# A change to a kernel

A Trainium2 kernel in raw Bass. Each change is traced through the code before it is run; then its result is given, and at the end why.

## The inputs

From the reference program:

~~~python
kernel_name = 'mk_perceiver_d4_seqx_r8_1b890d'
~~~

The reference program's inputs, by name, type and shape:

~~~text
x: float32 [1, 64, 128]
ctx_768: float32 [1, 6272, 96]
mask_BxS_bf1: bool [1, 64]
mask_BxS2_bf1: bool [1, 6272]
L0_xattn_Wq: float32 [128, 128]
L0_xattn_bq: float32 [128]
L0_xattn_Wk: float32 [96, 128]
L0_xattn_bk: float32 [128]
L0_xattn_Wv: float32 [96, 128]
L0_xattn_bv: float32 [128]
L0_xattn_Wo: float32 [128, 128]
L0_xattn_bo: float32 [128]
L0_xattn_ln_gamma: float32 [128]
L0_xattn_ln_beta: float32 [128]
L0_attn_ln0_g: float32 [128]
L0_attn_ln0_b: float32 [128]
L0_attn_ln1_g: float32 [128]
L0_attn_ln1_b: float32 [128]
L0_attn_time_decay: float32 [128]
L0_attn_time_first: float32 [128]
L0_attn_tm_k: float32 [128]
L0_attn_tm_v: float32 [128]
L0_attn_tm_r: float32 [128]
L0_attn_Wk: float32 [128, 128]
L0_attn_Wv: float32 [128, 128]
L0_attn_Wr: float32 [128, 128]
L0_attn_Wo: float32 [128, 128]
L0_attn_cm_k: float32 [128]
L0_attn_cm_r: float32 [128]
L0_attn_Wck: float32 [128, 512]
L0_attn_Wcv: float32 [512, 128]
L0_attn_Wcr: float32 [128, 128]
L0_ffn_w_router: float32 [128, 8]
L0_ffn_w1: float32 [8, 128, 512]
L0_ffn_b1: float32 [8, 512]
L0_ffn_w2: float32 [8, 512, 128]
L0_ffn_b2: float32 [8, 128]
L1_xattn_Wq: float32 [128, 128]
L1_xattn_bq: float32 [128]
L1_xattn_Wk: float32 [128, 96]
L1_xattn_bk: float32 [128]
L1_xattn_Wv: float32 [128, 96]
L1_xattn_bv: float32 [128]
L1_xattn_Wo: float32 [128, 128]
L1_xattn_bo: float32 [128]
L1_attn_w_qkv: float32 [128, 192]
L1_attn_w_o: float32 [128, 128]
L1_ffn_clip_x: float32 [1]
L1_ffn_clip_down: float32 [1]
L1_ffn_w_gate: float32 [352, 128]
L1_ffn_w_up: float32 [352, 128]
L1_ffn_w_down: float32 [128, 352]
L2_xattn_Wq: float32 [128, 128]
L2_xattn_Wk: float32 [96, 128]
L2_xattn_Wv: float32 [96, 128]
L2_xattn_W_film_in: float32 [128, 256]
L2_xattn_b_film_in: float32 [256]
L2_xattn_W_film_out: float32 [128, 256]
L2_xattn_b_film_out: float32 [256]
L2_xattn_g_norm_in: float32 [128]
L2_xattn_b_norm_in: float32 [128]
L2_xattn_g_norm_out: float32 [128]
L2_xattn_b_norm_out: float32 [128]
L2_xattn_g_ffn: float32 [128]
L2_xattn_b_ffn: float32 [128]
L2_xattn_W1: float32 [128, 512]
L2_xattn_b1: float32 [512]
L2_xattn_W2: float32 [512, 128]
L2_xattn_b2: float32 [128]
L2_xattn_log_dt: float32 [128]
L2_xattn_A_re: float32 [128, 64]
L2_xattn_A_im: float32 [128, 64]
L2_xattn_C_re: float32 [128, 64]
L2_xattn_C_im: float32 [128, 64]
L2_xattn_D_skip: float32 [128]
L2_xattn_mod_gate: float32 []
L2_attn_w_q: float32 [128, 128]
L2_attn_b_q: float32 [128]
L2_attn_w_k: float32 [128, 128]
L2_attn_b_k: float32 [128]
L2_attn_w_v: float32 [128, 128]
L2_attn_b_v: float32 [128]
L2_attn_w_o: float32 [128, 128]
L2_attn_b_o: float32 [128]
L2_ffn_in_proj_w: float32 [384, 128]
L2_ffn_in_proj_b: float32 [384]
L2_ffn_out_proj_w: float32 [128, 128]
L2_ffn_out_proj_b: float32 [128]
L2_ffn_ln1_g: float32 [128]
L2_ffn_ln1_b: float32 [128]
L2_ffn_ln2_g: float32 [128]
L2_ffn_ln2_b: float32 [128]
L2_ffn_w_group: float32 [128, 4]
L2_ffn_b_group: float32 [4]
L2_ffn_w_expert: float32 [4, 128, 2]
L2_ffn_b_expert: float32 [4, 2]
L2_ffn_w1: float32 [8, 128, 256]
L2_ffn_b1: float32 [8, 256]
L2_ffn_w2: float32 [8, 256, 128]
L2_ffn_b2: float32 [8, 128]
L3_xattn_Wq: float32 [128, 128]
L3_xattn_bq: float32 [128]
L3_xattn_Wkv: float32 [256, 96]
L3_xattn_bkv: float32 [256]
L3_xattn_Wo: float32 [128, 128]
L3_xattn_bo: float32 [128]
L3_attn_w_dec_attn: float32 [128, 128]
L3_attn_w_out: float32 [128, 256]
L3_attn_b_out: float32 [128]
L3_ffn_Wfc_s: float32 [128, 512]
L3_ffn_bfc_s: float32 [512]
L3_ffn_Wproj_s: float32 [512, 128]
L3_ffn_bproj_s: float32 [128]
L3_ffn_Wr: float32 [128, 8]
L3_ffn_Wfc: float32 [8, 128, 512]
L3_ffn_bfc: float32 [8, 512]
L3_ffn_Wproj: float32 [8, 512, 128]
L3_ffn_bproj: float32 [8, 128]
~~~

## The kernel

This version passes the check below. Parts that the changes do not touch are left out, as marked.

~~~python
from contextlib import ExitStack
from itertools import count, islice
import concourse.bass as bass
from concourse import mybir
import numpy as np
F32 = mybir.dt.float32
BF16 = mybir.dt.bfloat16
F16 = mybir.dt.float16
I32 = mybir.dt.int32
U8 = mybir.dt.uint8
ACT = mybir.ActivationFunctionType
ALU = mybir.AluOpType
# ... lines 13 to 19 left out
KEYS = 6272
# ... lines 21 to 24 left out
SUPER = 896
SUPERS = KEYS // SUPER
# ... lines 27 to 93 left out
    return sum(cols for _, _, cols in PACKS[pack])
# ... lines 95 to 123 left out
class Memory:
    def __init__(self, nc, ctx, dram):
# ... lines 126 to 138 left out
        self.ctx_top = sb("ctx_top", [CTX + 1, SUPERS + 1])
# ... lines 140 to 174 left out
        at, _, cols = column("rows", name)
# ... lines 176 to 200 left out
    for _ in range(count):
        mem.nc.tensor.matmul(mem.psum[:, 2, 0:512], mem.ones[:, :], spread(mem.ones[:, :], 1, [128, 4, 128]),
                             start=True, stop=True)
def pool_value_ones(mem, event):
    pool = mem.nc.gpsimd
    mem.pool_step(pool.memset(mem.values[:, KT_TILES * TILE_VALUES:], 0.0))
    pool.memset(mem.value_pairs[:, :, 2 * DH:PAIR], 1.0).then_inc(event, 1)
class EarlyValues:
    def __init__(self, mem, pack):
        self.mem, self.pack = mem, pack
        self.projected, self.copied = mem.sem(f"{pack}_early_projected"), mem.sem(f"{pack}_early_copied")
        self.units_projected = self.units_copied = 0
    def tiles(self, unit):
        first = unit // 2 * TPS + unit % 2 * 4
        tiles = range(first, first + (3 if unit % 2 else 4))
        return tiles, self.mem.psum[:, 5 + unit % 2, 0:len(tiles) * C]
    def pe(self, pe, count):
        for unit in range(self.units_projected, self.units_projected + count):
            tiles, bank = self.tiles(unit)
            if unit == 0:
                pe.wait_ge(self.mem.loaded[self.pack], 16)
                pe.wait_ge(self.mem.ones_row, 2)
            if unit >= 2:
                pe.wait_ge(self.copied, unit - 1)
            for i, t in enumerate(tiles):
                last = self.mem.nc.tensor.matmul(
                    bank[:, i * C:(i + 1) * C], self.mem.ctx_t[0:CTX + 1, t * 128:(t + 1) * 128],
                    self.mem.w(self.pack, "Wv"), start=True, stop=True)
            last.then_inc(self.projected, 1)
        self.units_projected += count
    def act(self, act, count):
        for unit in range(self.units_copied, self.units_copied + count):
            tiles, bank = self.tiles(unit)
            act.wait_ge(self.projected, unit + 1)
            self.mem.nc.scalar.activation(
                self.mem.value_pairs[:, tiles[0] * PAIRS:(tiles[-1] + 1) * PAIRS, 0:2 * DH],
                bank.rearrange("p (n r) -> p n r", r=2 * DH), ACT.Identity).then_inc(self.copied, 1)
        self.units_copied += count
def load_pack(mem, sp, pack):
    sp.dma_start(mem.packs[pack][:, :], mem.dram[pack]).then_inc(mem.loaded[pack], 16)
def load_later(mem, sp):
    for pack in ["l0a", "l0f"]:
        load_pack(mem, sp, pack)
    sp.dma_start(mem.experts[:, 0:width("experts0")], mem.dram["experts0"]).then_inc(mem.loaded["experts0"], 16)
    for pack in ["l1x", "l1a", "l1f", "l3f"]:
        load_pack(mem, sp, pack)
def stage_load(mem):
    nc, dram = mem.nc, mem.dram
    constants_set = mem.sem("constants_set")
    with nc.Block(no_gpsimd_drain=True) as block:
        @block.sync
        def _(sp):
            sp.dma_start(mem.x[:, :], dram["x"]).then_inc(mem.loaded["x"], 16)
            sp.dma_start(mem.packs["l0x"][:, 0:3 * C], dram["l0x"][:, 0:3 * C]).then_inc(mem.loaded["l0x"], 16)
            sp.dma_start(mem.packs["consts"][:, 0:CONSTS_FIRST], dram["consts"][:, 0:CONSTS_FIRST])\
                .then_inc(mem.loaded["consts_first"], 16)
            sp.dma_start(mem.rows[:, 0:C], dram["rows"][:, 0:C].to_broadcast([T, C]))\
                .then_inc(mem.loaded["rows_first"], 16)
            load_context(mem, sp)
        @block.vector
        def _(dve):
            nc.vector.memset(mem.ones[:, :], 1.0).then_inc(constants_set, 1)
            nc.vector.memset(mem.minus_half[:, :], -0.5).then_inc(constants_set, 1)
            ones_row(mem, nc.vector, 0)
            dve.wait_ge(constants_set, 2)
        @block.gpsimd
        def _(pool):
            ones_row(mem, nc.gpsimd, 1)
        @block.tensor
        def _(pe):
            pe.wait_ge(constants_set, 1)
            warm(mem, pe, WARMING)
def stage_first_attention(mem):
    nc = mem.nc
    pe_done, act_done, dve_done, pool_done = mem.pe_done, mem.act_done, mem.dve_done, mem.pool_done
    step = mem.dve_step
    pack = "l0x"
    ps = mem.psum
    ident = mem.w("consts", "ident")
    four_heads = mem.w("consts", "four_heads")
    NUMERATOR_BANK, DEN_BANK, Y_BANK, O_BANK = 1, 2, 0, 3
    RING, PROBS = 2, 4
# ... lines 283 to 289 stand in the diff
    act_done.stage("Q_stack")
    pe_done.stage("xnT", "Qp", "QT", "key_bound", "own", "projected")
    dve_done.stage("var", "xn", "xnT", "q_sum", "Qn", "QT", "Q_parts", "bounds", "key_gain", "weighed",
                   "OT", "out_var", "x")
    pool_done.stage("rstd", "q_rsqrt", "out_rstd")
    def sem(name):
        return mem.sem(f"{pack}_{name}")
    keys_projected, high_ready, low_ready = sem("keys_projected"), sem("high_ready"), sem("low_ready")
    stacked = [sem(f"stacked{b}") for b in range(len(BATCHES))]
    rows_ready, turned, queries_stacked, first_stacked = (
        sem("rows_ready"), sem("turned"), sem("queries_stacked"), sem("first_stacked"))
    def stacked_with(u):
        return stacked[next(b for b, (lo, hi) in enumerate(BATCHES) if lo <= u < hi)], 16 * len(OF_SYNC[0] if u == 0 else blocks)
    values_projected, values_copied = sem("values_projected"), sem("values_copied")
    scores_ready, probs_ready = sem("scores_ready"), sem("probs_ready")
    pv_done = sem("pv_done")
    squares_ready, norms_ready = sem("squares_ready"), sem("norms_ready")
    key_rsqrt_ready, scales_ready = sem("key_rsqrt_ready"), sem("scales_ready")
    def tiles_of(u):
        return slice(u * TPS, (u + 1) * TPS)
    stack = mem.wide[:, :].bitcast(F16).rearrange("p (u g k) -> p u g k", u=SUPERS, g=G)
    parts_of_keys = mem.experts[:, 0:KEYS].bitcast(F16).rearrange("p (u n k) -> p u n k", u=SUPERS, n=2)
    probs = mem.ring[:, 0:PROBS * H * T].rearrange("p (b n) -> p b n", b=PROBS)
    wo_halves = mem.w(pack, "Wo").rearrange("p (b n) -> p b n", b=2)
    own_head = mem.w("consts", "own_head").rearrange("p (a n) -> p a n", a=2)
    own_sum = mem.w("consts", "own_sum").rearrange("p (a n) -> p a n", a=2)
    with ExitStack() as local:
        def sb(name, shape, dt=F32):
            return local.enter_context(nc.sbuf_tensor(f"{pack}_{name}", shape, dt))
        keys_abs = sb("keys_abs", [CTX + 1, C])
        key_gain, exp_gain = sb("key_gain", [C, 1]), sb("exp_gain", [C, 1])
        bound, power, inverse = sb("bound", [C, 1]), sb("power", [C, 1]), sb("inverse", [C, 1])
        zeros16 = sb("zeros16", [1, 4 * T], BF16)
        xnT = sb("xnT", [C, T])
        QT = sb("QT", [C, T])
        Qbd = sb("Qbd", [C, HG, T])
        Q_high, Q_low = sb("Q_high", [C, HG * T], F16), sb("Q_low", [C, HG * T], F16)
        Q_stack = sb("Q_stack", [C, G, HG * T], F16)
        OT = sb("OT", [C, 2, T])
        weighed, rden = sb("weighed", [C, 2, 2, T]), sb("rden", [C, 2, T])
        residual = sb("residual", [T, C])
        Qp, Qn, sq = sb("Qp", [T, C]), sb("Qn", [T, C]), sb("sq", [T, C])
        q_sum, q_rsqrt = sb("q_sum", [T, 1]), sb("q_rsqrt", [T, 1])
        squares = mem.experts[:, KEYS:KEYS + 2 * SUPER].rearrange("p (n k) -> p n k", n=2)
        norm_rows = mem.experts[0:64, KEYS + 2 * SUPER:KEYS + 2 * SUPER + 512]            .rearrange("q (p t) -> q p t", t=4)
        key_sums, key_scale = sb("key_sums", [128, KT_TILES]), sb("key_scale", [128, KT_TILES])
        z, zn = sb("z", [T, C]), sb("zn", [T, C])
        with nc.Block(no_gpsimd_drain=True) as block:
            @block.sync
            def _(sp):
                sp.dma_start(mem.packs["consts"][:, CONSTS_FIRST:], mem.dram["consts"][:, CONSTS_FIRST:])\
                    .then_inc(mem.loaded["consts"], 16)
                sp.dma_start(mem.rows[:, C:], mem.dram["rows"][:, C:].to_broadcast([T, width("rows") - C]))\
                    .then_inc(mem.loaded["rows"], 16)
                sp.dma_start(mem.mask8[:, :], mem.dram["context_mask"]).then_inc(mem.loaded["mask"], 16)
                sp.dma_start(mem.packs["l0x"][:, 3 * C:], mem.dram["l0x"][:, 3 * C:])\
                    .then_inc(mem.loaded["l0x_rest"], 16)
                def turn_norms(u):
                    sp.wait_ge(rows_ready, u + 1)
                    for quarter, first, tiles in [(0, 0, 4), (1, 4, 3)]:
                        sp.dma_start(key_sums[:, u * TPS + first:u * TPS + first + tiles],
                                     norm_rows[32 * quarter:32 * quarter + 1, :, 0:tiles]).then_inc(turned, 16)
                def stack_keys(b):
                    lo, hi = BATCHES[b]
                    sp.wait_ge(high_ready, 2 * hi)
                    sp.wait_ge(low_ready, 2 * hi)
                    for g, block_row in OF_SYNC[b]:
                        sp.dma_start(stack[32 * block_row:32 * block_row + 32, lo:hi, g, :],
                                     parts_of_keys[32 * g:32 * g + 32, lo:hi, block_row % 2, :]).then_inc(stacked[b], 16)
                sp.wait_ge(*dve_done.at("Q_parts"))
                for g in range(G):
                    for block_row in range(2):
                        sp.dma_start(Q_stack[32 * block_row:32 * block_row + 32, g, :], Q_high[32 * g:32 * g + 32, :])\
                            .then_inc(queries_stacked, 16)
                turn_norms(0)
                stack_keys(0)
                turn_norms(1)
# ... lines 367 to 378 stand in the diff
                sp.wait_ge(turned, 32 * SUPERS)
                sp.wait_ge(norms_ready, SUPERS)
                load_later(mem, sp)
            @block.tensor
            def _(pe):
                def keys(n):
                    if n >= 2:
                        pe.wait_ge(low_ready, n - 1)
                        pe.wait_ge(squares_ready, n - 1)
                    nc.tensor.matmul(ps[:, 1 + n % 2, 0:HALF], mem.w(pack, "Wk"),
                                     mem.ctx_t[0:CTX + 1, n * HALF:(n + 1) * HALF], start=True, stop=True)\
                        .then_inc(keys_projected, 1)
                def values(u):
                    if u >= 2:
                        pe.wait_ge(values_copied, u - 1)
                    for j in range(TPS):
                        key = u * SUPER + j * 128
                        last = nc.tensor.matmul(ps[:, 4 + 2 * (u % 2) + j // 4, (j % 4) * C:(j % 4 + 1) * C],
                                                mem.ctx_t[0:CTX + 1, key:key + 128], mem.w(pack, "Wv"),
                                                start=True, stop=True)
                    last.then_inc(values_projected, 1)
                def norms(u):
                    pe.wait_ge(squares_ready, 2 * u + 2)
                    if u:
                        pe.wait_ge(rows_ready, u)
                    for quarter, first, tiles in [(0, 0, 4), (1, 4, 3)]:
                        last = nc.tensor.matmul(ps[32 * quarter:32 * quarter + 32, 0, 0:128 * tiles], mem.ones[:, 0:32],
                                                squares[:, u % 2, 128 * first:128 * (first + tiles)],
                                                start=True, stop=True)
                    last.then_inc(norms_ready, 1)
                warm(mem, pe, 2)
                pe.wait_ge(mem.loaded["consts_first"], 16)
                pe.wait_ge(*dve_done.at("xn"))
                nc.tensor.transpose(ps[0:C, 3, 0:T], mem.xn[:, :], ident[0:T, 0:T]).then_inc(*pe_done.mark("xnT"))
                pe.wait_ge(mem.loaded[pack], 16)
                pe.wait_ge(mem.ones_row, 2)
                pe.wait_ge(mem.loaded["ctx0"], 16)
                values(0)
                pe.wait_ge(*dve_done.at("xnT"))
                nc.tensor.matmul(ps[0:T, 3, 192:320], xnT[:, :], mem.w(pack, "Wq"), start=True, stop=True)\
                    .then_inc(*pe_done.mark("Qp"))
                values(1)
                pe.wait_ge(mem.loaded["ctx1"], 16)
                values(2)
                pe.wait_ge(*dve_done.at("Qn"))
                nc.tensor.transpose(ps[0:C, 3, 320:384], Qn[:, :], ident[0:T, 0:T]).then_inc(*pe_done.mark("QT"))
                keys(0)
                keys(1)
                values(3)
                norms(0)
                pe.wait_ge(mem.loaded["ctx2"], 16)
                values(4)
                pe.wait_ge(*dve_done.at("bounds"))
                nc.tensor.matmul(ps[:, 3, 64:192], mem.ones[0:CTX + 1, :], keys_abs[:, :], start=True, stop=True)\
                    .then_inc(*pe_done.mark("key_bound"))
                values(5)
                pe.wait_ge(mem.loaded["ctx3"], 16)
                values(6)
                keys(2)
                keys(3)
                norms(1)
                keys(4)
                pe.wait_ge(*act_done.at("Q_stack"))
                pe.wait_ge(queries_stacked, 16 * 2 * G)
                pe.wait_ge(values_copied, SUPERS)
                pe.wait_ge(mem.value_ones, 1)
                def scores(t):
                    u, j, pair = t // TPS, t % TPS, 2 * (t % RING)
                    pe.wait_ge(*stacked_with(u))
                    if t >= RING:
                        pe.wait_ge(probs_ready, t - RING + 1)
                    for g in range(G):
                        last = nc.tensor.matmul(ps[:, 4 + pair + g // 2, (g % 2) * 256:(g % 2 + 1) * 256],
                                                stack[0:STACK, u, g, j * 128:(j + 1) * 128],
                                                Q_stack[0:STACK, g, :], start=True, stop=True)
                    last.then_inc(scores_ready, 1)
                def weigh(t):
                    pe.wait_ge(probs_ready, t + 1)
                    for pair in range(PAIRS):
                        quarter, half, at = pair % 4, pair // 4, t * TILE_VALUES + pair * PAIR
# ... lines 459 to 463 left out
                def prepare(t):
                    for tile in (t, t + 1):
                        u, j = tile // TPS, tile % TPS
                        if j == 0 and u + 2 < SUPERS:
                            norms(u + 2)
                        if j in (2, 4) and u + AHEAD < SUPERS:
# ... lines 470 to 501 left out
            def _(act):
# ... lines 503 to 538 left out
                for t in range(KT_TILES):
# ... lines 540 to 550 left out
                    if j in (3, 5) and u + AHEAD < SUPERS:
                        square(2 * (u + AHEAD) + j // 4)
            @block.gpsimd
            def _(pool):
# ... lines 555 to 565 left out
                for u in range(SUPERS):
# ... lines 567 to 571 left out
            def _(dve):
# ... lines 573 to 636 left out
                step(v.tensor_reduce(mem.ctx_top[:, SUPERS:SUPERS + 1], mem.ctx_top[:, 0:SUPERS], AX_X, ALU.max))
                v.tensor_scalar(keys_abs[:, :], keys_abs[:, :], mem.ctx_top[:, SUPERS:SUPERS + 1], None, ALU.mult)\
# ... lines 639 to 661 left out
                for u in range(2, SUPERS):
# ... lines 663 to 732 left out
def stage_long_attention(mem, level):
# ... lines 734 to 743 left out
    HALVES = 2 * SUPERS
    STACK = 98
    BATCHES = [(0, 2), (2, 4), (4, 6), (6, 7)]
# ... lines 747 to 761 left out
    order += [p for u in range(2, SUPERS) for p in [("V", u), ("K", 2 * u), ("K", 2 * u + 1)]]
# ... lines 763 to 773 left out
    stacked = [sem(f"stacked{b}") for b in range(len(BATCHES))]
# ... lines 775 to 783 left out
    def stacked_with(u):
        return stacked[next(b for b, (lo, hi) in enumerate(BATCHES) if lo <= u < hi)], 16 * PER_BATCH
# ... lines 786 to 789 left out
    stack = mem.wide[:, :].bitcast(F16).rearrange("p (u g k) -> p u g k", u=SUPERS, g=G)
    parts_of_keys = mem.experts[:, 0:KEYS].bitcast(F16).rearrange("p (u n k) -> p u n k", u=SUPERS, n=2)
# ... lines 792 to 798 left out
    with ExitStack() as local:
# ... lines 800 to 826 left out
        with nc.Block(no_gpsimd_drain=True) as block:
            @block.sync
            def _(sp):
                for b, (lo, hi) in enumerate(BATCHES):
# ... lines 831 to 847 left out
            def _(pe):
# ... lines 849 to 880 left out
                nc.tensor.matmul(ps[:, 0, 320:321], keys_abs[:, :], mem.ctx_top[:, SUPERS:SUPERS + 1],
# ... lines 882 to 900 left out
                if ready < SUPERS:
                    pe.wait_ge(values_copied, SUPERS - ready)
# ... lines 903 to 2237 left out
def stage_topk_attention(mem):
# ... lines 2239 to 2265 left out
    with ExitStack() as local:
        def sb(name, shape, dt=F32):
            return local.enter_context(nc.sbuf_tensor("l2x_" + name, shape, dt))
        S = mem.wide[:, :].rearrange("p (r k) -> p r k", r=R)
        left = mem.values[:, 0:KEYS]
        ctx_tiles = mem.ring[:, :]
        zeros16 = sb("zeros16", [1, CHUNK], BF16)
        refuse = sb("refuse", [128, 128], BF16)
        not_chosen = mem.ring[:, 0:KEYS // 2].bitcast(BF16)
        token8 = sb("token8", [C, T], U8)
        token_mask = sb("token_mask", [C, T])
        zT, QT, Qbd = sb("zT", [C, T]), sb("QT", [C, T]), sb("Qbd", [C, H2, T])
        Q_ctx = sb("Q_ctx", [CTX + 2, H2 * T])
        state_kernel = StateKernel(mem, sb)
        candidates = sb("candidates", [128, CHUNKS, 8])
        best, best_exp = sb("best", [128, TOPK // 8, 8]), sb("best_exp", [128, TOPK // 8, 8])
        minus_max = sb("minus_max", [128, R])
        total, inverse = sb("total", [128, R]), sb("inverse", [128, R])
        pick = sb("pick", [128, R, 2 * T])
        turnedT = mem.values[:, 0:KT_TILES * T].rearrange("p (n t) -> p n t", t=T)
        pooled, pooledT, contextT = sb("pooled", [2 * T, CTX]), sb("pooledT", [CTX, T]), sb("contextT", [C, T])
        a, aT = sb("a", [T, C]), sb("aT", [C, T])
        spare = mem.experts[:, StateKernel.COLUMNS:]
        film, pre, hidden = (spare[:, n * 4 * T:(n + 1) * 4 * T].rearrange("p (n t) -> p n t", t=T) for n in range(3))
        padded = spare[:, 12 * T:14 * T - 1]
        products = mem.values[:, 0:T * T].rearrange("p (t l) -> p t l", l=T)
        mixed = sb("mixed", [C, T])
        x_mid, h, hT = sb("x_mid", [T, C]), sb("h", [T, C]), spare[:, 14 * T:15 * T]
        out = a
        with nc.Block(no_gpsimd_drain=True) as block:
            @block.sync
            def _(sp):
                for name in ["l2a", "l2f", "l3a"]:
                    load_pack(mem, sp, name)
                sp.dma_start(token8[:, :], mem.dram["token_mask"].to_broadcast([C, T])).then_inc(masks_loaded, 16)
                sp.wait_ge(remade, CHUNKS)
                sp.dma_start(ctx_tiles, mem.dram["ctx_tiles"]).then_inc(tiles_loaded, 16)
                sp.wait_ge(tiles_loaded, 16)
            @block.tensor
            def _(pe):
                def keep_on(count):
                    for _ in range(count):
                        nc.tensor.matmul(ps[:, 3, :], mem.ones[0:CTX + 1, :], mem.ctx_t[0:CTX + 1, 0:CHUNK],
                                         start=True, stop=True)
                keep_on(3)
                pe.wait_ge(*dve_done.at("z"))
                pe.wait_ge(mem.loaded["l2x"], 16)
                nc.tensor.transpose(ps[0:C, 0, 0:T], mem.xn[:, :], ident[0:T, 0:T]).then_inc(*pe_done.mark("zT"))
                pe.wait_ge(*dve_done.at("zT"))
                nc.tensor.matmul(ps[0:C, 0, 128:192], w("Wq"), zT[:, :], start=True, stop=True)\
                    .then_inc(*pe_done.mark("QT"))
                keep_on(1)
                pe.wait_ge(*dve_done.at("Qbd"))
                nc.tensor.matmul(ps[0:CTX, 0, 256:512], w("WkT"), Qbd[:, :, :], start=True, stop=True)\
                    .then_inc(*pe_done.mark("Q_ctx"))
                keep_on(1)
                pe.wait_ge(*dve_done.at("Q_ctx"))
                pe.wait_ge(mem.loaded["mask"], 32)
                for r in range(R):
                    for c in range(CHUNKS):
                        lo, hi = chunk_keys(c)
                        n = r * CHUNKS + c
                        if n >= 4:
                            pe.wait_ge(scores_copied, n - 3)
                        bank = ps[:, 4 + n % 4, 0:hi - lo]
                        nc.tensor.matmul(bank, Q_ctx[:, 128 * r:128 * r + 128], mem.ctx_t[:, lo:hi],
                                         start=True, stop=True).then_inc(scores_ready, 1)
                pe.wait_ge(*dve_done.at("a"))
                nc.tensor.transpose(ps[0:C, 0, 64:128], a[:, :], ident[0:T, 0:T]).then_inc(*pe_done.mark("aT"))
                pe.wait_ge(scores_copied, R * CHUNKS)
                for c in range(CHUNKS):
                    lo, hi = chunk_keys(c)
                    if c >= 4:
                        pe.wait_ge(weighed, c - 3)
                    pe.wait_ge(masked, next(n for n, (_, end) in enumerate(MASK_PIECES, 1) if c < end))
                    bank = ps[:, 4 + c % 4, 0:hi - lo]
                    nc.tensor.matmul(bank, refuse[:, :], not_chosen[:, lo:hi], start=True, stop=False)
                    nc.tensor.matmul(bank, Q_ctx[:, 0:128], mem.ctx_t[:, lo:hi], start=False, stop=True)\
                        .then_inc(remade, 1)
                pe.wait_ge(weighed, CHUNKS)
                for b in range(BLOCKS):
                    nc.tensor.matmul(ps[:, 1 + b, :], zeros16[:, 0:128], zeros16[:, :], start=True, stop=False)
# ... lines 2348 to 2354 stand in the diff
                    for t in range(KT_TILES):
                        at = t % TPB
                        if at == 0 and r == R - 1:
                            pe.wait_ge(kept, t // TPB + 1)
                        last = nc.tensor.matmul(ps[:, 1 + t // TPB, at * T:(at + 2) * T],
                                                S[:, r, t * 128:(t + 1) * 128], pick[:, r, :],
                                                start=False,
                                                stop=r == R - 1 and at == TPB - 1)
                        if r == R - 1 and at == TPB - 1:
                            last.then_inc(turned, 1)
                pe.wait_ge(tiles_loaded, 16)
                for t in range(KT_TILES):
                    if t % TPB == 0:
                        pe.wait_ge(turned_copied, t // TPB + 1)
                    side = slice((t % 2) * T, (t % 2 + 1) * T)
                    last = nc.tensor.matmul(ps[side, 0, 0:CTX], turnedT[:, t, :],
                                            ctx_tiles[:, t * CTX:(t + 1) * CTX],
                                            start=t < 2, stop=t >= KT_TILES - 2)
                last.then_inc(*pe_done.mark("pooled"))
                pe.wait_ge(*dve_done.at("pooled"))
                nc.tensor.matmul(ps[0:CTX, 1, 0:T], pooled[:, :], mem.w("consts", "both_halves"), start=True,
                                 stop=True)\
                    .then_inc(*pe_done.mark("pooledT"))
                pe.wait_ge(*dve_done.at("pooledT"))
                nc.tensor.matmul(ps[0:C, 0, 0:T], w("Wv"), pooledT[:, :], start=True, stop=True)\
                    .then_inc(*pe_done.mark("contextT"))
                pe.wait_ge(*dve_done.at("contextT"))
                for n in range(4):
                    half = slice((n % 2) * C, (n % 2 + 1) * C)
                    last = nc.tensor.matmul(ps[0:C, 4, n * T:(n + 1) * T],
                                            w(["W_film_in", "W_film_out"][n // 2])[:, half], contextT[:, :],
                                            start=True, stop=True)
                last.then_inc(*pe_done.mark("film"))
                pe.wait_ge(*dve_done.at("film_out"))
                nc.tensor.transpose(ps[0:T, 6, 0:C], mixed[:, :], ident).then_inc(*pe_done.mark("mixed"))
                pe.wait_ge(*dve_done.at("h"))
                nc.tensor.transpose(ps[0:C, 0, 0:T], h[:, :], ident[0:T, 0:T]).then_inc(*pe_done.mark("hT"))
                pe.wait_ge(*dve_done.at("hT"))
                for n in range(HID // C):
                    last = nc.tensor.matmul(ps[0:C, 1, n * T:(n + 1) * T], w("W1")[:, n * C:(n + 1) * C],
                                            hT[:, :], start=True, stop=True)
                last.then_inc(*pe_done.mark("hidden"))
                pe.wait_ge(*act_done.at("hidden"))
                for n in range(HID // C):
                    last = nc.tensor.matmul(ps[0:T, 2, 0:C], hidden[:, n, :], w("W2")[:, n * C:(n + 1) * C],
                                            start=n == 0, stop=n == HID // C - 1)
                last.then_inc(*pe_done.mark("out"))
            @block.scalar
            def _(act):
                for n in range(R * CHUNKS):
                    lo, hi = chunk_keys(n % CHUNKS)
                    act.wait_ge(scores_ready, n + 1)
                    nc.scalar.activation(S[:, n // CHUNKS, lo:hi], ps[:, 4 + n % 4, 0:hi - lo], ACT.Identity)\
                        .then_inc(scores_copied, 1)
                state_kernel.act(act)
                for r in range(R):
                    if r == R - 1:
                        act.wait_ge(*dve_done.at(f"max{r}"))
                        nc.scalar.activation(S[:, r, :], S[:, r, :], ACT.Exp, bias=minus_max[:, r:r + 1])\
                            .then_inc(*act_done.mark(f"exp{r}"))
                    act.wait_ge(*dve_done.at(f"best{r}"))
                    nc.scalar.activation(best_exp[:, :, :], best[:, :, :], ACT.Exp, bias=minus_max[:, r:r + 1],
                                         accum_out=total[:, r:r + 1]).then_inc(*act_done.mark(f"total{r}"))
                    if r == 0:
                        act.wait_ge(*dve_done.at("left0"))
                        act.wait_ge(*dve_done.at("refuse"))
                        for first, end in MASK_PIECES:
                            keys = slice(chunk_keys(first)[0], chunk_keys(end - 1)[1])
                            ins = nc.scalar.activation(not_chosen[:, keys], left[:, keys], ACT.Relu,
                                                       bias=mem.ones[:, 0:1], scale=2.0 ** -126)
                            ins.then_inc(masked, 1)
                        for c in range(CHUNKS):
                            lo, hi = chunk_keys(c)
                            act.wait_ge(remade, c + 1)
                            nc.scalar.activation(S[:, 0, lo:hi], ps[:, 4 + c % 4, 0:hi - lo], ACT.Exp,
                                                 bias=minus_max[:, 0:1]).then_inc(weighed, 1)
                for b in range(BLOCKS):
                    lo, hi = b * TPB, min(KT_TILES, (b + 1) * TPB)
                    act.wait_ge(turned, b + 1)
                    nc.scalar.activation(turnedT[:, lo:hi, :],
# ... lines 2435 to 2622 left out
def layouts(a):
# ... lines 2624 to 2709 left out
    out["bias_rows"] = np.full((2, SUPERS, G, SUPER), BIAS_ROW, np.float16)
# ... lines 2711 to 2725 left out
~~~

## The check

Each version is built for the chip and then run in the instruction-level simulator with its race detector on. The run must end, and the outputs must be finite and agree with the reference within bounds. A version can fail by a data race, a semaphore race, a deadlock, NaN or inf, wrong values, a read of memory that it has not written, or a refusal by the build. The simulator fills memory that was never written with NaN and refuses most reads of bytes that still belong to an earlier tile.

## Change 1, to the kernel above

~~~diff
--- before.py
+++ after.py
@@ -283,7 +283,7 @@
     HALVES = 2 * SUPERS
     STACK = 96
     AHEAD = 3
-    BATCHES = [(0, 1), (1, 3), (3, 4), (4, 5), (5, 7)]
+    BATCHES = [(u, u + 1) for u in range(SUPERS)]
     blocks = [(g, block_row) for g in range(G) for block_row in range(3)]
     OF_POOL = [(g, 2) for g in range(2)]
     OF_SYNC = [[block for block in blocks if b or block not in OF_POOL] for b in range(len(BATCHES))]
@@ -367,12 +367,9 @@
                 stack_keys(1)
                 turn_norms(2)
                 stack_keys(2)
-                turn_norms(3)
-                stack_keys(3)
-                turn_norms(4)
-                turn_norms(5)
-                stack_keys(4)
-                turn_norms(6)
+                for u in range(3, SUPERS):
+                    stack_keys(u)
+                    turn_norms(u)
                 for lo, _ in BATCHES:
                     sp.wait_ge(*stacked_with(lo))
                 sp.wait_ge(first_stacked, 16 * len(OF_POOL))
@@ -2348,7 +2345,7 @@
                 for r in range(R):
                     if r == R - 1:
                         pe.wait_ge(*dve_done.at(f"best{r}"))
-                        for _ in range(10):
+                        for _ in range(6):
                             nc.tensor.matmul(ps[:, 0, :], mem.ones[0:CTX + 1, :], mem.ctx_t[0:CTX + 1, 0:CHUNK],
                                              start=True, stop=True)
                     pe.wait_ge(*dve_done.at(f"picks{r}"))
~~~

### Trace

1. The diff, hunk by hunk.
 - Hunk 1 alters `BATCHES` in `stage_first_attention`: five batches become seven, one per unit u = 0..6. It touches the length of `OF_SYNC`, the semaphores `stacked{b}`, the `lo:hi` range of each stacking DMA, and `stacked_with`.
 - Hunk 2 alters the SP order after `stack_keys(2)`: `stack_keys(u)` then `turn_norms(u)` for u = 3..6. It touches `stack` (in `mem.wide`), `parts_of_keys` (in `mem.experts`), `key_sums`, and the waits on `high_ready`, `low_ready` and `rows_ready`.
 - Hunk 3 cuts a loop of filler matmuls in `stage_topk_attention` from 10 to 6. It touches PSUM bank 0 and no semaphore.

2. Batch arithmetic. `SUPERS = KEYS // SUPER` = 6272 // 896 = 7, so the list is (0,1), (1,2), ..., (6,7). It covers every unit once. `stacked` gets seven semaphores, indices 0..6. The SP calls are `stack_keys(0)`, `(1)`, `(2)`, then `(3)`..`(6)`: every index once, none out of range. The turns are 0, 1, 2, 3..6, each once.

3. Do the increments match what PE waits for? The DMAs read slices `32 * g:32 * g + 32` of 128 partitions, so G is taken as 4 and `blocks` has 12 entries. `OF_POOL` holds 2, so `OF_SYNC[0]` has 10 and `OF_SYNC[b]`, b >= 1, has 12. For u = 0, `stacked_with` gives (`stacked[0]`, 160): 10 DMAs times 16. For u = 3 it gives (`stacked[3]`, 192): 12 times 16. For u = 6 it gives (`stacked[6]`, 192). Each wait equals the total of its semaphore, so no partial mixture of increments can meet it. The Trainium skill's DMA page says only the full 16 per DMA means that all data landed; the total demands all of them.

4. Does a batch read key parts before they exist? `stack_keys(b)` waits `high_ready` and `low_ready` for `2 * hi`. Unit 1 now waits 4 and reads `lo:hi` = 1:2, halves 2 and 3. Unit 2 waits 6, unit 5 waits 12, unit 6 waits 14. Each threshold covers both halves of the unit copied. Unit 1 formerly waited 6 because its batch held unit 2 as well; now it reads only unit 1, so 4 is enough. Closed.

5. DMA legality. The old list had `(0, 1)`, `(3, 4)` and `(4, 5)`, so a middle dimension of size 1 was already in use. The new APs start at partition 32 * block_row or 32 * g, carry 32 partitions, and have 896 contiguous F16 elements per row. Partition steps come from dim 0 only. Descriptor counts go down per DMA. Nothing illegal arises.

6. Exact order in units. Before: turn 0, stack 0, turn 1, stack {1,2}, turn 2, stack 3, turn 3, stack 4, turn 4, turn 5, stack {5,6}, turn 6. After: turn 0, stack 0, turn 1, stack 1, turn 2, stack 2, stack 3, turn 3, stack 4, turn 4, stack 5, turn 5, stack 6, turn 6. Two real moves: unit 2 is stacked after turn 2 rather than before, and unit 5 is stacked before turn 5 rather than after it.

7. Could the unit 2 move deadlock? SP now blocks at turn 2 on `rows_ready` 3 before stacking unit 2. Those rows need `norms(2)`, issued by `prepare` at tile 0 (u = 0, j = 0, u + 2 = 2). `norms(2)` waits `squares_ready` 6 and `rows_ready` 2; neither names `stacked[2]`. PE needs `stacked[2]` first at t = 14, after units 0 and 1, and those need stacks 0 and 1, both issued before turn 2. No cycle through it.

8. Could the unit 5 move deadlock? `stack_keys(5)` waits 12 on both semaphores, hence halves 10 and 11. The guard `j in (2, 4) and u + AHEAD < SUPERS` with AHEAD = 3 puts that work in unit 2's tiles, and the printed `square(2 * (u + AHEAD) + j // 4)` gives 10 at j = 3 and 11 at j = 5 for u = 2. Unit 2's scores need stack 2, already issued. Turn 5 needs `norms(5)` at u = 3, j = 0, which comes after those keys on PE, so SP's new order follows PE's production order. The rest is monotone: stack 3 (unit 0), turn 3 (unit 1, j = 0), stack 4 (unit 1), turn 4 (unit 2, j = 0), stack 5 (unit 2), turn 5 (unit 3, j = 0), stack 6 (unit 3), turn 6 (unit 4, j = 0).

9. Could the producer of `low_ready` itself sit behind turn 5? Its lines are left out. What is printed: `keys(n)` waits `low_ready` n - 1, and the old program stacked units 3, 4 and 6 ahead of turns 3, 4 and 6. The new order asks for unit 5 the relation already satisfied for its neighbours. The loop `for u in range(2, SUPERS)` gives no printed ground for unit 5 differing. This leaves a small uncertainty, not a failure.

10. `turned` and `norm_rows`: `turn_norms(u)` still waits `rows_ready` u + 1 and increments `turned` by 32 in the order u = 0..6. Does moving stacks around let two turns mingle? Turns 4 and 5 stood back to back before, so no stack between turns can be what separates them there; the `rows_ready` wait stands in every turn. The release wait `turned` 32 * 7 = 224 stays. The code that rewrites `norm_rows` is left out and untouched.

11. Reuse of `experts`. `load_later` writes the experts region after SP waits `stacked_with(lo)` for every batch, now seven waits covering all seven semaphores, plus `first_stacked` 32, `turned` 224 and `norms_ready` 7. No stacking DMA can still be reading `parts_of_keys`. The Pool share, `first_stacked`, concerns batch 0, whose range (0, 1) is unchanged; its lines are left out.

12. Names and supply. `sem(f"stacked{b}")` gives two more names, `l0x_stacked5` and `l0x_stacked6`. The long stage's own list and prefix are separate. The core has 256 semaphores, of which some are reserved; the total in use cannot be formed from the printed lines, so two more is only a slight risk.

13. Hunk 3. The fillers are `start=True, stop=True` matmuls into bank 0 with operands unchanged and no `then_inc`. Does anything read their output? The next use of bank 0 is the pooled group `ps[side, 0, 0:CTX]` with `start=t < 2`, which clears the bits in its own quadrants and overwrites. The skill's TensorE page says matmuls complete in program order, so fewer of them change no result. No wait was removed: `best{r}` stays before the loop and `picks{r}` after it.

14. Weighing. Every count balances at 160 or 192, all seven batches are waited for before the experts are overwritten, and from unit 3 on the SP order follows PE's order. The riskiest new access is unit 5 stacked ahead of turn 5, closed by `sp.wait_ge(low_ready, 2 * hi)` together with the unit 2 placement of its keys. The forecast is a pass, with left-out lines the remaining doubt.

Verdict before the run: it passes the check (chance of passing: 88 in 100).

### Result

The version passed the check.

## Why change 1 passed

A near version deadlocked:

~~~text
DeadlockException: Deadlock detected!
simulate(): machine quiescent with 17 timeline(s) still parked — deadlock:
  core 0 I-1273: parked on SemWait { wait: SyncWait { sync_type: semaphore, id: 153, ant_name: Some("l0x_scores_ready"), wait_mode: sem_ge_imm, wait_value: Some(36), wait_reg: None }, receive_overhead_ns: 4 }
  core 0 I-1345: parked on SemWait { wait: SyncWait { sync_type: semaphore, id: 128, ant_name: Some("dve_done"), wait_mode: sem_ge_imm, wait_value: Some(12), wait_reg: None }, receive_overhead_ns: 35 }
[cut]
~~~

From that version to this one:

~~~diff
--- before.py
+++ after.py
@@ -368,10 +368,7 @@
                 turn_norms(2)
                 stack_keys(2)
-                turn_norms(3)
-                stack_keys(3)
-                turn_norms(4)
-                turn_norms(5)
-                stack_keys(4)
-                turn_norms(6)
+                for u in range(3, SUPERS):
+                    stack_keys(u)
+                    turn_norms(u)
                 for lo, _ in BATCHES:
                     sp.wait_ge(*stacked_with(lo))
~~~

Seven batches need seven stacking calls, and the easiest way to break the change is to lengthen `BATCHES` while SP still makes five. The loop `for u in range(3, SUPERS):` with `stack_keys(u)` adds indices 3 to 6 to the printed calls 0, 1 and 2. Each of the seven `stacked` semaphores therefore reaches its total: 160 for unit 0, 192 for the others.

The near version differs only there. It calls `stack_keys(3)` and `stack_keys(4)` and never 5 or 6, so nothing increments `stacked[5]` or `stacked[6]`. PE stops at `pe.wait_ge(*stacked_with(u))` for its first tile of unit 5, t = 5 * 7 = 35, after 35 increments of `l0x_scores_ready`. The message shows I-1273 waiting for 36, the first missing one. That waiter is likely the ACT loop over tiles, whose lines are left out. I-1345, on `dve_done` 12, is likely downstream. SP would also stop at `stacked_with(5)`.

The rule comes from the code: a wait is met only if the increments it counts are issued. In the kernel before the change the same five calls sufficed, because `BATCHES` had five entries and (5, 7) covered units 5 and 6. The new order is safe as well: the printed guards put `norms(5)` at unit 3 and, by the printed `square` indices, likely put unit 5's keys in unit 2's tiles (the body of PE's guard is left out); the pass agrees.

On a chip. No chip run of this version is shown, and a pass in the simulator leaves that open.

The trace in hindsight. Step 2 decided it: seven semaphores, and calls 0 to 6 "every index once, none out of range". Step 3's totals, 10 * 16 = 160 and 12 * 16 = 192, recount correctly.

Step 5 is false in "Descriptor counts go down per DMA": batches (0, 1), (3, 4) and (4, 5) held one unit already, so only the DMAs of (1, 3) and (5, 7) shrink.

Step 7 leaned on left-out lines for the call to `keys(5)`, which `squares_ready` 6 needs; step 9 guessed at the producer of `low_ready`; step 3 inferred G = 4. The pass settles, for the simulator, the order doubts of steps 7 to 9 and the semaphore supply of step 12.

To carry over. When a list of DMA batches changes length, count the issuing calls against the new indices as well as the increments per wait, since a semaphore whose batch is never issued stops the first consumer of that unit.
